# A change to a kernel

A Trainium2 kernel in raw Bass. Each change is traced through the code before it is run; then its result is given, and at the end why.

## The inputs

From the reference program:

~~~python
kernel_name = 'mk_recurrent_d2_jaxref_r8_a1a90c'
~~~

The reference program's inputs, by name, type and shape:

~~~text
L0_attn_x: float32 [4, 1024, 128]
L0_attn_g1: float32 [128]
L0_attn_b1: float32 [128]
L0_attn_Wqkv_a: float32 [128, 384]
L0_attn_bqkv_a: float32 [384]
L0_attn_Wp_a: float32 [128, 128]
L0_attn_bp_a: float32 [128]
L0_attn_Wqkv_s: float32 [128, 384]
L0_attn_bqkv_s: float32 [384]
L0_attn_Wo_s: float32 [128, 128]
L0_attn_bo_s: float32 [128]
L0_attn_Wo: float32 [128, 128]
L0_attn_bo: float32 [128]
L0_attn_gm: float32 [128]
L0_attn_bm: float32 [128]
L0_attn_W1: float32 [128, 512]
L0_attn_b1m: float32 [512]
L0_attn_W2: float32 [512, 128]
L0_attn_b2m: float32 [128]
L0_ffn_W_fc: float32 [512, 128]
L0_ffn_ln_w: float32 [512]
L0_ffn_ln_b: float32 [512]
L0_ffn_W_proj: float32 [128, 512]
L1_attn_wq: float32 [1024, 128]
L1_attn_wk: float32 [1024, 128]
L1_attn_wv: float32 [1024, 128]
L1_attn_wo: float32 [128, 1024]
L1_ffn_w_gate: float32 [352, 128]
L1_ffn_w_up: float32 [352, 128]
L1_ffn_w_down: float32 [128, 352]
~~~

## The kernel

This version passes the check below. Parts that the changes do not touch are left out, as marked.

~~~python
from contextlib import ExitStack
import numpy as np
import concourse.bass as bass
from concourse import mybir
F32 = mybir.dt.float32
F32R = mybir.dt.float32r
BF16 = mybir.dt.bfloat16
I32 = mybir.dt.int32
ALU = mybir.AluOpType
ACT = mybir.ActivationFunctionType
X = mybir.AxisListType.X
NB, L, C = 4, 1024, 128
P = 128
T = L // P
H0, E0 = 16, 8
GR, GH = 4, 4
HH = 2 * GH
H1, E1 = 16, 64
FF, FB = 512, 4
FI = 352
QB = 16
# ... lines 22 to 24 left out
LN_EPS = 1e-5
# ... lines 26 to 32 left out
R_BV, R_BO, R_B2 = 0, 256, 384
R_N = 512
JOBS = (
    [("xaT", "a", 0), ("ks", "a", 1), ("qa", "a", 2), ("ka", "v", 3), ("qs", "a", 1), ("xnT", "v", 0),
     ("v0", "v", 2), ("v1", "v", 3), ("ktok", "a", 0), ("kv", "v", 1),
     ("den", "v", 2), ("inter", "a", 3),
     ("sumT", "a", 0), ("fT_0", "a", 1), ("mixed", "v", 2), ("fT_1", "a", 3), ("fT_2", "a", 0), ("fT_3", "a", 1),
# ... lines 40 to 50 left out
    def __init__(self, sem, per_seq, before=0):
        self.sem, self.per_seq, self.before = sem, per_seq, before
# ... lines 53 to 72 left out
def place_uses():
    size = [1 if name in range(4) else 2 for name in USES]
    last, first_bank = [-4, -3, -2, -1], []
    for u, n in enumerate(size):
        _, at = min((max(last[at:at + n]), at) for at in range(0, 4, n))
        first_bank.append(at)
        last[at:at + n] = [u] * n
    before = []
    last = [u - NU for u in last]
    for u, n in enumerate(size):
        at = first_bank[u]
        before.append(max(last[at:at + n]))
# ... lines 85 to 92 stand in the diff
            return ctx.enter_context(nc.sbuf_tensor(name, shape, dt))
        def sem(name):
            return ctx.enter_context(nc.semaphore(name))
        def sig(name, per_seq, before=0):
            return Signal(sem(name), per_seq, before)
# ... lines 98 to 100 left out
        row = sb("row", [P, R_N])
# ... lines 102 to 121 left out
        xs = sb("xs", [P, T, C])
        xn = sb("xn", [P, T, C])
        xa = sb("xa", [P, T, C])
        tmp = sb("tmp", [P, T, C])
        st = sb("st", [P, 8, T])
        hst = sb("hst", [P, 5, T])
        xnT = sb("xnT", [P, L])
        xaT = sb("xaT", [P, L])
        big = sb("big", [P, 8 * L])
        big0, big1 = big[:, 0:4 * L], big[:, 4 * L:8 * L]
# ... lines 132 to 135 left out
        NQ = T * FI
        work = sb("work", [P, 4 * NQ])
        kaT, qf, kf, z0, z1, z2, z3, interT, ktok_, state_ = (work[:, k * L:(k + 1) * L] for k in range(10))
        ktok, state = (w.rearrange("p (t c) -> p t c", t=T) for w in (ktok_, state_))
        qa_, qz_, qy_, qs_ = (work[:, k * NQ:(k + 1) * NQ] for k in range(4))
        val = sb("val", [P, T, 2 * C])
        rdenT = kaT
        winT = sb("winT", [P, L])
        linT = sb("linT", [P, L])
        sumT = sb("sumT", [P, L])
        x1 = sb("x1", [P, T, C])
        s0 = sb("s0", [P, T, C])
        gate = sb("gate", [P, T, C])
        xc = sumT[:, :].rearrange("p (t c) -> p t c", t=T)
        wnat = x1[:, 0:2 * 3, :].rearrange("p (k t) c -> p k t c", k=2)
        wdn = s0[:, :, :].rearrange("p t c -> p (t c)")[:, 0:FI]
# ... lines 152 to 157 left out
        den = sb("den", [P, 4, GH])
# ... lines 159 to 166 left out
        y_hi, y_lo, x_hi, x_lo = (sb(name, [P, L], F32R)[:, :] for name in ("y_hi", "y_lo", "x_hi", "x_lo"))
        Z = linT[:, :].rearrange("p (t c) -> p t c", t=T)
        pb = [probs[:, k * L:(k + 1) * L] for k in range(4)]
# ... lines 170 to 173 left out
        qfm = [w[:, :, :] for w in (x1, s0, gate)]
        vdiff = interT.rearrange("p (t c) -> p t c", t=T)
        qsc = sb("qsc", [P, 2, NQ // QB])
        hh = big0[:, 0:NQ].rearrange("p (t n) -> p t n", t=T)
        hq = big1[:, 0:NQ].rearrange("p (t n) -> p t n", t=T)
        sg = sb("sg", [P, 2, FI])
        hqT = big0[:, 0:3 * L].rearrange("p (k r) -> p k r", k=3)
# ... lines 181 to 185 left out
        def jflat(name):
            return flat(JOBS[JOB[name]][2])
        def jtiles(name):
            return tiles(JOBS[JOB[name]][2])
# ... lines 190 to 195 left out
        x_in = sig("x_in", 16)
# ... lines 197 to 200 left out
        by_v = sig("drained_by_vector", sum(e == "v" for _, e, _ in JOBS))
        by_a = sig("drained_by_scalar", sum(e == "a" for _, e, _ in JOBS))
        v_own = sem("v_own")
        stat_in = sig("stat_in", 5)
        rstd_out = sig("rstd_out", 5)
        xn_ready = sig("xn_ready", 5)
# ... lines 207 to 212 left out
        win_exp = sig("win_exp", 32)
        win_rden = sig("win_rden", 32)
        win_norm = sig("win_norm", 32)
        win_tr = sig("win_tr", 32)
# ... lines 217 to 222 stand in the diff
        win_out = sig("win_out", T)
        lin_a = sig("lin_a", 32)
        lin_am = sig("lin_am", 32)
        lin_pv = sig("lin_pv", 32)
        lin_out = sig("lin_out", T)
# ... lines 228 to 247 left out
        fsign = sig("fp4_sign", 2)
        fscale = sig("fp4_scale", 1)
# ... lines 250 to 255 left out
        def drained(eng, b, name):
            k = JOB[name]
            eng.wait_ge(*(by_v if JOBS[k][1] == "v" else by_a)(b, drained_count(k)))
        @block.sync
        def _(sp):
# ... lines 261 to 264 left out
            sp.dma_start(row[:, :], rtab.partition_broadcast(P)).then_inc(loaded, 16)
# ... lines 266 to 271 left out
            def load_x(b):
                sp.dma_start(xs[:, :, :], x[b].rearrange("(t p) c -> p t c", p=P)).then_inc(x_in.sem, 16)
            def sequence(b, last):
                sp.wait_ge(*xn_ready(b, 4))
                load_x(b if last else b + 1)
                with sp.Fori(0, H1) as h:
                    sp.wait_ge(t_full, b * (H1 * NT) + h * NT + (2 + T_IDX["B"] + 1))
# ... lines 279 to 284 left out
            with sp.Fori(0, NB - 1) as b:
# ... lines 286 to 288 left out
            sp.wait_ge(*x_in(NB, 16))
            sp.wait_ge(hw_in, 16 * (NB * H1 + 2))
        @block.gpsimd
        def _(pool):
# ... lines 293 to 297 left out
            def rstd(b, k, dst, src):
                pool.wait_ge(*stat_in(b, k + 1))
                pool.tensor_tensor(dst, src, mhalf[:, :], ALU.pow).then_inc(rstd_out.sem, 1)
            def first_norms(b):
                rstd(b, 0, st[:, 3, :], st[:, 2, :])
                rstd(b, 1, st[:, 5, :], st[:, 4, :])
            first_norms(0)
            with pool.Fori(0, NB) as b:
                steps = [0]
                def step(ins):
                    steps[0] += 1
                    ins.then_inc(p_own.sem, 1)
                def link(ins):
                    step(ins)
                    pool.wait_ge(*p_own(b, steps[0]))
# ... lines 313 to 318 stand in the diff
                        pool.wait_ge(*stored(b, 0))
                    if n >= 3:
                        pool.wait_ge(*lin_a(b, 4 * (n - 2)))
                    pool.tensor_tensor(qfm[n % 3], qf[:, n * P:(n + 1) * P].unsqueeze(1).broadcast_to([P, HH, P]),
                                       hmask.unsqueeze(2).broadcast_to([P, HH, P]), ALU.mult)\
                        .then_inc(qfm_ready.sem, 1)
                for s in range(4 * T):
# ... lines 326 to 329 left out
                    pool.tensor_tensor(p[:, :, :], p[:, :, :],
                                       rdn[:, s % 4, :].unsqueeze(2).broadcast_to([P, GH, P]),
# ... lines 332 to 335 left out
                for k in range(3, 5):
                    rstd(b, k, st[:, 3, :], st[:, 2, :])
                first_norms(b + 1)
                b3 = lambda ap: ap.rearrange("p (n q) -> p n q", q=QB)
                scale = lambda k: qsc[:, k, :].unsqueeze(2).broadcast_to([P, NQ // QB, QB])
                pool.wait_ge(*fsign(b, 2))
                pool.wait_ge(*fscale(b, 1))
# ... lines 343 to 345 left out
                def over(k):
                    mid, half_steps = midpoints[k]
                    step(pool.tensor_scalar(z[k % 2], qa_, mid, half_steps, ALU.is_gt, ALU.mult))
                link(pool.tensor_tensor(b3(qa_), b3(qa_), scale(1), ALU.mult))
                step(pool.tensor_tensor(b3(qs_), b3(qs_), scale(0), ALU.mult))
                step(pool.tensor_scalar(qy_, qa_, 0.25, None, ALU.is_gt))
                over(0)
                for k in range(len(midpoints)):
                    pool.wait_ge(*p_own(b, steps[0]))
                    step(pool.tensor_tensor(qy_, qy_, z[k % 2], ALU.add))
# ... lines 356 to 358 left out
                pool.tensor_tensor(hq_, qy_, qs_, ALU.mult).then_inc(hq_ready.sem, 1)
                assert steps[0] == p_own.per_seq, steps
        @block.scalar
        def _(act):
            act.wait_ge(loaded, 16 * 9)
            for dst, src in ((ident_b, C_ID), (causal_b, C_CAUS)):
                act.activation(dst[:, :], cst[:, src:src + P], ACT.Copy).then_inc(set_a, 1)
            for k in range(2):
                act.activation(qs_[:, k * 3 * P:(k + 1) * 3 * P], wnat[:, k, :, :].rearrange("p t c -> p (t c)"),
                               ACT.Sign).then_inc(set_a, 1)
            act.activation(qs_[:, 6 * P:6 * P + FI], wdn[:, :], ACT.Sign).then_inc(set_a, 1)
            act.wait_ge(set_v, 16)
            act.sem_inc(u_free, NU)
            with act.Fori(0, NB) as b:
# ... lines 373 to 375 left out
                act.activation(xaT[:, :], jflat("xaT"), ACT.Identity, bias=vec[:, V_B1:V_B1 + 1],
                               scale=vec[:, V_G1:V_G1 + 1]).then_inc(by_a.sem, 1)
                def features(job, neg_part, pos_part, bias, minus_bias, scale):
                    full(job)
                    act.activation(neg_part[:, :], jflat(job), ACT.Relu, bias=minus_bias, scale=-scale)\
                       .then_inc(feat_neg.sem, 1)
                    act.activation(pos_part[:, :], jflat(job), ACT.Relu, bias=bias, scale=scale).then_inc(by_a.sem, 1)
# ... lines 383 to 386 left out
                for j in range(HH):
                    ins = act.activation(qam[:, 0:T // 2, j, :], jtiles("qa")[:, 0:T // 2, :], ACT.Identity,
                                         bias=bqa_m[:, j:j + 1], scale=hmask_s[:, j:j + 1])
                ins.then_inc(by_a.sem, 1)
                features("qs", z0, z1, bqs_s[:, 0:1], bqs_neg[:, 0:1], WIN_SCALE)
                full("ktok")
                act.activation(ktok[:, :, :], jtiles("ktok"), ACT.Copy).then_inc(by_a.sem, 1)
# ... lines 394 to 399 left out
                for s in range(4 * T):
# ... lines 401 to 406 left out
                    for j in range(GH):
                        ins = act.activation(pr[s % 4][:, j, :], S[:, j, P:2 * P], ACT.Exp,
                                             bias=nmx[:, s % 4, j:j + 1], accum_out=den[:, s % 4, j:j + 1])
# ... lines 410 to 412 left out
                full("inter")
                act.activation(interT[:, P:L], jflat("inter")[:, P:L], ACT.Copy).then_inc(by_a.sem, 1)
# ... lines 415 to 423 left out
                def drain_fT(f):
                    full(f"fT_{f}")
                    act.activation(hidT[:, f, :], jflat(f"fT_{f}"), ACT.Identity,
# ... lines 427 to 429 left out
                act.activation(sumT[:, :], jflat("sumT"), ACT.Identity, bias=bsum[:, 0:1]).then_inc(by_a.sem, 1)
# ... lines 431 to 433 left out
                act.activation(gate[:, :, :], jtiles("ffn"), ACT.Silu).then_inc(by_a.sem, 1)
                full("hT")
                act.activation(xaT[:, :], jflat("hT"), ACT.Identity, bias=vec[:, V_BM:V_BM + 1],
                               scale=vec[:, V_GM:V_GM + 1]).then_inc(by_a.sem, 1)
                for f in range(FB):
                    full(f"w1_{f}")
                    act.activation(h1T[:, f, :], jflat(f"w1_{f}"), ACT.Gelu,
                                   bias=vec[:, V_B1M + f:V_B1M + f + 1]).then_inc(by_a.sem, 1)
                def gate_and_up():
                    for t in range(T):
                        full(f"gu_{t}")
                        if t >= 2:
                            act.wait_ge(*by_v(b, drained_count(JOB[f"gu_{t - 2}"])))
                        act.activation(sg[:, t % 2, :], jflat(f"gu_{t}")[:, 0:FI], ACT.Silu).then_inc(up_done.sem, 1)
                    act.wait_ge(*by_v(b, drained_count(JOB[f"gu_{T - 1}"])))
                    hidden = hh.rearrange("p t n -> p (t n)")
                    act.activation(qa_[:, :], hidden, ACT.Abs)
                    act.activation(qs_[:, :], hidden, ACT.Sign).then_inc(fsign.sem, 1)
                act.wait_ge(*xn_ready(b, 4))
                act.activation(qs_[:, 0:L], xn[:, :, :].rearrange("p t c -> p (t c)"), ACT.Sign)\
                   .then_inc(fsign.sem, 1)
                drained(act, b, "x1T")
                act.activation(x_hi, xnT[:, :], ACT.Copy).then_inc(x_hi_ready.sem, 1)
                def l1_head(i, first):
                    for u, use in enumerate(USES):
                        if use == "Y":
# ... lines 460 to 482 stand in the diff
                    act.activation(hqT[0:n, k, :], jflat(f"hqT_{k}")[0:n, :], ACT.Copy).then_inc(by_a.sem, 1)
                full("down")
                act.activation(gate[:, :, :], jtiles("down"), ACT.Silu).then_inc(by_a.sem, 1)
        @block.vector
        def _(dve):
            own = [0]
            def bc(ap, n):
                return ap.unsqueeze(2).broadcast_to([P, ap.shape[1], n])
            def bcm(ap, n):
                return ap.unsqueeze(1).broadcast_to([P, n, ap.shape[1]])
            def fp4(link, src, dst, sgn, nblk):
                a = qa_[:, 0:nblk * QB]
                z = qz_[:, 0:nblk * QB]
                y = qy_[:, 0:nblk * QB]
                sc, rs = qsc[:, 0, 0:nblk], qsc[:, 1, 0:nblk]
                b3 = lambda ap: ap.rearrange("p (n q) -> p n q", q=QB)
                link(dve.tensor_reduce(sc, b3(src), X, ALU.max, apply_absolute_value=True))
                link(dve.tensor_scalar(sc, sc, 1.0 / 6.0, 1e-12, ALU.mult, ALU.max))
                link(dve.reciprocal(rs, sc))
                link(dve.tensor_tensor(b3(y), b3(src), bc(rs, QB), ALU.mult))
                link(dve.scalar_tensor_tensor(a, y, -1.0, y, ALU.mult, ALU.max))
                link(dve.tensor_scalar(z, a, 5.0, 2.0, ALU.is_gt, ALU.mult))
                link(dve.scalar_tensor_tensor(y, a, 3.5, z, ALU.is_gt, ALU.add))
                link(dve.scalar_tensor_tensor(z, a, 2.5, y, ALU.is_gt, ALU.add))
                link(dve.tensor_scalar(y, z, 2.0, None, ALU.mult))
                link(dve.scalar_tensor_tensor(z, a, 1.75, y, ALU.is_gt, ALU.add))
                link(dve.scalar_tensor_tensor(y, a, 1.25, z, ALU.is_gt, ALU.add))
                link(dve.scalar_tensor_tensor(z, a, 0.75, y, ALU.is_gt, ALU.add))
                link(dve.scalar_tensor_tensor(y, a, 0.25, z, ALU.is_gt, ALU.add))
                link(dve.scalar_tensor_tensor(b3(z), b3(sgn), 0.5, bc(sc, QB), ALU.mult, ALU.mult))
                return dve.tensor_tensor(dst, y, z, ALU.mult)
            def slink(ins):
                own[0] += 1
                ins.then_inc(v_own, 1)
                dve.wait_ge(v_own, own[0])
            dve.wait_ge(loaded, 16 * 9)
            dve.wait_ge(pool_const, 4)
            for k, w in enumerate((W_FC, W_PROJ)):
                dve.tensor_reduce(rsum[:, k:k + 1], wts[:, w:w + FF], X, ALU.add, apply_absolute_value=True)\
                   .then_inc(set_v, 1)
            dve.wait_ge(set_pe, 1)
            slink(dve.tensor_scalar(half[:, 0:2], bank(0)[:, 0:2], 1.0 / (FF * C), 1e-6, ALU.mult, ALU.add))
            slink(dve.tensor_scalar(half[:, 2:4], half[:, 0:2], -0.5, None, ALU.mult))
            slink(dve.tensor_scalar(half[:, 0:2], half[:, 0:2], 0.5, None, ALU.mult))
            for k, w in enumerate((W_FC, W_PROJ)):
                m = wts[:, w:w + FF]
                slink(dve.tensor_scalar(qa_[:, 0:FF], m, half[:, 2 + k:3 + k], None, ALU.is_lt))
                slink(dve.scalar_tensor_tensor(qz_[:, 0:FF], m, half[:, k:k + 1], qa_[:, 0:FF], ALU.is_gt, ALU.subtract))
# ... lines 531 to 538 left out
            dve.tensor_tensor(bsum[:, :], vec[:, V_BPA:V_BPA + 1], vec[:, V_BOS:V_BOS + 1], ALU.add).then_inc(set_v, 1)
            dve.wait_ge(set_a, 5)
            for k in range(2):
                src = wnat[:, k, :, :].rearrange("p t c -> p (t c)")
                fp4(slink, src, src, qs_[:, k * 3 * P:(k + 1) * 3 * P], 3 * P // QB).then_inc(set_v, 1)
                dve.wait_ge(set_v, 17 + k)
            fp4(slink, wdn[:, :], wdn[:, :], qs_[:, 6 * P:6 * P + FI], FI // QB).then_inc(set_v, 1)
# ... lines 546 to 550 left out
                dve.tensor_copy(wdT[0:n, k, :], bank(2 + k)[0:n, 2 * P:3 * P]).then_inc(set_v, 1)
            dve.wait_ge(t_full, 1)
            dve.tensor_copy(G_hi[:, :], bank(4)[:, 0:P]).then_inc(g_hi_ready, 1)
            dve.wait_ge(g_hi_ready, 1)
            dve.tensor_tensor(G_lo[:, :], bank(4)[:, 0:P], G_hi[:, :], ALU.subtract).then_inc(t_free, 1)
# ... lines 556 to 573 stand in the diff
                dve.tensor_scalar(st[:, 4, :], st[:, 7, :], LN_EPS, None, ALU.add).then_inc(stat_in.sem, 1)
# ... lines 575 to 581 stand in the diff
                def link(ins):
                    own[0] += 1
                    ins.then_inc(v_own, 1)
                    dve.wait_ge(v_own, b * V_STEPS + (setup_steps + own[0]))
                def full(name):
                    dve.wait_ge(*filled(b, JOB[name] + 1))
                full("qa")
                for j in range(HH):
                    ins = dve.tensor_scalar(qam[:, T // 2:T, j, :], jtiles("qa")[:, T // 2:T, :],
                                            hmask_s[:, j:j + 1], bqa_m[:, j:j + 1], ALU.mult, ALU.add)
                ins.then_inc(masked_q.sem, 1)
                full("ka")
                dve.tensor_scalar(kaT[:, :], jflat("ka"), vec[:, V_BKA:V_BKA + 1], None, ALU.add)\
                   .then_inc(by_v.sem, 1)
                for k, (pos_part, ee, ff) in enumerate(((z3, z2, kf), (z1, z0, qf))):
                    if k:
                        full("xnT")
                        dve.tensor_copy(xnT[:, :], jflat("xnT")).then_inc(by_v.sem, 1)
                    dve.wait_ge(*feat_exp(b, k + 1))
                    dve.scalar_tensor_tensor(ff[:, :], ee[:, :], 0.0001, pos_part[:, :], ALU.add, ALU.add)\
                       .then_inc(feat.sem, 1)
                for k in range(2):
                    full(f"v{k}")
                    dve.tensor_tensor(val[:, 4 * k:4 * k + 4, :],
                                      jflat(f"v{k}").rearrange("p (t n) -> p t n", n=2 * C),
                                      bcm(row[:, R_BV:R_BV + 2 * C], 4), ALU.add).then_inc(by_v.sem, 1)
                full("kv")
                dve.tensor_tensor(tmp[:, 0:T - 1, :], jtiles("kv")[:, 0:T - 1, :],
                                  bcm(cst[:, C_BLK:C_BLK + P], T - 1), ALU.mult).then_inc(by_v.sem, 1)
                def beside_window(s):
                    if s == 1:
                        drained(dve, b, "kv")
                        link(dve.tensor_copy(state[:, 1, :], tmp[:, 0, :]))
                    if 2 <= s < T:
                        if s > 2:
                            dve.wait_ge(*state_step(b, s - 2))
                        dve.tensor_tensor(state[:, s, :], state[:, s - 1, :], tmp[:, s - 1, :], ALU.add)\
                           .then_inc(state_step.sem, 1)
                    if s == T:
                        dve.wait_ge(*feat(b, 2))
                        link(dve.tensor_tensor_scan(z0[:, :], kf[:, :], kf[:, :], 0.0, ALU.add, ALU.bypass))
# ... lines 623 to 626 left out
                def win_front(s):
                    n = s // 4
                    S = pair[s % 2][:, :, :].rearrange("p a n -> p (a n)").rearrange("p (j k) -> p j k", j=GH)
                    if s < 4:
                        scores_there(s)
                        own[0] += 1
                        dve.memset(poke[:, s:s + 1], 0.0).then_inc(v_own, 1)
                    before = S[:, :, 0:P] if n else bcm(neg[:, :], GH)
                    link(dve.copy_predicated(S[:, :, P:2 * P], bcm(cst[:, C_JGT:C_JGT + P].bitcast(I32), GH), before))
                    dve.tensor_reduce(nmx[:, s % 4, :], S[:, :, P:2 * P], X, ALU.max, negate=True)\
                       .then_inc(win_max.sem, 1)
                def win_recip(s):
                    dve.wait_ge(*win_exp(b, s + 1))
                    dve.reciprocal(rdn[:, s % 4, :], den[:, s % 4, :]).then_inc(win_rden.sem, 1)
                def win_mask(s):
# ... lines 642 to 646 left out
                    dve.tensor_tensor(ptc[s % 3][:, :, :], ptp[s % 3][:, :, :], bcm(cst[:, C_KLE:C_KLE + P], GH),
                                      ALU.mult).then_inc(win_pt.sem, 1)
                def pick(n):
                    link(dve.tensor_tensor(ext[:, :, :], bank(6 + n % 2).rearrange("p (j r) -> p j r", j=GH),
                                           bc(gmask, P), ALU.mult))
                    return ext[:, :, :].rearrange("p j r -> p r j")
                def win_extract(n):
                    dve.wait_ge(*win_pv(b, 4 * n + 4))
                    dve.tensor_reduce(winT[:, n * P:(n + 1) * P], pick(n), X, ALU.add).then_inc(win_out.sem, 1)
# ... lines 656 to 665 left out
                def lin_evac(s):
# ... lines 667 to 669 left out
                    dve.tensor_tensor(am[s % 3][:, :, :], bank(s % 4).rearrange("p (j r) -> p j r", j=GH),
                                      bcm(cst[:, C_KLE:C_KLE + P], GH), ALU.mult).then_inc(lin_am.sem, 1)
                def lin_extract(n):
                    at = slice(n * P, (n + 1) * P)
                    dve.wait_ge(*lin_pv(b, 4 * n + 4))
                    link(dve.tensor_reduce(red[:, :], pick(n), X, ALU.add))
                    src = red
                    if n:
                        link(dve.tensor_tensor(red2[:, :], red[:, :], interT[:, at], ALU.add))
# ... lines 679 to 691 stand in the diff
                        dve.wait_ge(*fc_gelu(b, T))
                        dve.tensor_scalar(hst[:, 1, :], hst[:, 0, :], -1.0 / FF, None, ALU.mult)\
                           .then_inc(hid_mean.sem, 1)
                    if s == 24:
                        dve.wait_ge(*hid_sq(b, 1))
                        dve.tensor_scalar(hst[:, 3, :], hst[:, 2, :], 1.0 / FF, LN_EPS, ALU.mult, ALU.add)\
                           .then_inc(stat_in.sem, 1)
                    if s == 27:
                        dve.wait_ge(*rstd_out(b, 3))
                    if 27 <= s < 27 + T:
                        t = s - 27
# ... lines 703 to 711 stand in the diff
                full("mlp")
                dve.tensor_tensor(s0[:, :, :], jtiles("mlp"), s0[:, :, :], ALU.add).then_inc(by_v.sem, 1)
                drained(dve, b, "ffn")
                drained(dve, b, "mlp")
                link(dve.tensor_tensor(tmp[:, :, :], s0[:, :, :], gate[:, :, :], ALU.mult))
                link(dve.tensor_tensor(x1[:, :, :], tmp[:, :, :], xs[:, :, :], ALU.add))
                center(link, b, 4, x1[:, :, :])
                dve.tensor_tensor(xn[:, :, :], xc[:, :, :], bc(st[:, 3, :], C), ALU.mult).then_inc(xn_ready.sem, 1)
                dve.wait_ge(*xn_ready(b, 4))
                full("x1T")
                dve.tensor_copy(xnT[:, :], jflat("x1T")).then_inc(by_v.sem, 1)
# ... lines 723 to 731 stand in the diff
                    for t in range(T):
                        dve.wait_ge(*up_done(b, t + 1))
                        dve.tensor_tensor(hh[:, t, :], jflat(f"gu_{t}")[:, 512:512 + FI], sg[:, t % 2, :],
                                          ALU.mult).then_inc(by_v.sem, 1)
                    drained(dve, b, f"gu_{T - 1}")
                def l_front(i, k):
                    q = ORDER[k]
                    dve.wait_ge(u_full, i * NU + USE[q] + 1)
                    dve.tensor_reduce(nm1[:, q:q + 1], used(q)[:, 0:(q + 1) * P], X, ALU.max, negate=True)\
                       .then_inc(l_max, 1)
                def l_normalize(i, k):
                    q, w = ORDER[k], (ORDER[k] + 1) * P
                    dve.wait_ge(u_free, i * NU + (NU + USE[q] + 1))
                    dve.reciprocal(rd1[:, q:q + 1], dn1[:, q:q + 1]).then_inc(l_own, 1)
# ... lines 746 to 748 left out
                def l_evac(i, k, first):
                    q = ORDER[k]
                    for g, js in enumerate(groups_of(q)):
# ... lines 752 to 754 left out
                        if pi >= NPT or not first:
                            dve.wait_ge(l_pv, i * NPV + pi - NPT + 1)
                        dve.tensor_copy(pt[pi % NPT][:, 0:len(js), :],
                                        bank(4 + ti % 2).rearrange("p (j r) -> p j r", j=4)[:, 0:len(js), :])\
                           .then_inc(t_free, 1)
                def y_rest(i):
# ... lines 761 to 767 stand in the diff
                    if not first:
# ... lines 769 to 774 stand in the diff
                            n = T_IDX["G"] + 2
                            dve.wait_ge(t_full, i * NT + n + 1)
                            dve.tensor_copy(G_hi[:, :], bank(4 + n % 2)[:, 0:P]).then_inc(g_hi_ready, 1)
                            dve.wait_ge(g_hi_ready, i + 2)
                            dve.tensor_tensor(G_lo[:, :], bank(4 + n % 2)[:, 0:P], G_hi[:, :], ALU.subtract)\
                               .then_inc(t_free, 1)
                        if k == FOLD_AT["B"]:
                            n = T_IDX["B"] + 2
                            dve.wait_ge(t_full, i * NT + n + 1)
                            dve.tensor_copy(Bv[:, :], bank(4 + n % 2)[:, 0:P]).then_inc(t_free, 1)
                        if k >= T_LAG:
                            l_evac(i, k - T_LAG, first)
                        if k:
                            l_normalize(i, k - 1)
# ... lines 789 to 806 stand in the diff
                l_normalize(tail, 7)
                l_evac(tail, 7, False)
                dve.wait_ge(l_pv, (b + 1) * (H1 * NPV))
                dve.tensor_copy(s0[:, :, :], tiles(3)).then_inc(acc_out.sem, 1)
                drained(dve, b, "down")
                dve.wait_ge(*acc_out(b, 1))
                link(dve.tensor_tensor(tmp[:, :, :], s0[:, :, :], gate[:, :, :], ALU.mult))
                dve.tensor_tensor(x1[:, :, :], tmp[:, :, :], x1[:, :, :], ALU.add).then_inc(ready, 1)
                assert own[0] == V_STEPS, own[0]
        @block.tensor
        def _(pe):
# ... lines 818 to 843 left out
            with pe.Fori(0, NB) as b:
                def begin(name):
                    k = before_on_pair(JOB[name])
                    if k is not None:
                        drained(pe, b, JOBS[k][0])
                def end(ins):
                    ins.then_inc(filled.sem, 1)
                def transpose_tiles(name, src):
                    begin(name)
                    for t in range(T):
                        ins = pe.transpose(jtiles(name)[:, t, :], src[:, t, :], ident)
                    end(ins)
                def wide(name, lhsT, rhs):
                    begin(name)
                    for a in range(2):
                        ins = mm(jflat(name)[:, a * 512:(a + 1) * 512], lhsT, rhs[:, a * 512:(a + 1) * 512])
                    end(ins)
                pe.wait_ge(*xn_ready(b, 2))
                transpose_tiles("xaT", xa)
                drained(pe, b, "xaT")
# ... lines 864 to 867 left out
                transpose_tiles("xnT", xn)
                pe.wait_ge(*masked_q(b, 1))
                for k in range(2):
                    begin(f"v{k}")
                    for t in range(4 * k, 4 * k + 4):
                        for a, w in enumerate((W_QKVA, W_QKVS)):
                            at = (t % 4) * 2 * C + a * C
                            ins = mm(jflat(f"v{k}")[:, at:at + C], xaT[:, t * P:(t + 1) * P],
# ... lines 876 to 879 left out
                for t in range(T):
                    ins = pe.transpose(jtiles("ktok")[:, t, :], kf[:, t * P:(t + 1) * P], ident)
                end(ins)
                begin("kv")
                drained(pe, b, "ktok")
                drained(pe, b, "v1")
                for n in range(T - 1):
                    ins = mm(jtiles("kv")[:, n, :], ktok[:, n, :], val[:, n, C:2 * C])
                end(ins)
                for s in range(4 * T + 5):
                    if s == 1:
                        drained(pe, b, "kv")
# ... lines 892 to 934 left out
                    ins = mm(jtiles("inter")[:, n, :], state[:, n, :], qf[:, n * P:(n + 1) * P])
                end(ins)
                for s in range(4 * T + 2):
# ... lines 938 to 947 left out
                    if s < T:
                        if s >= 2:
                            pe.wait_ge(*fc_gelu(b, s - 1))
                        elif s == 0:
                            drained(pe, b, "den")
                            drained(pe, b, "xnT")
                        mm(bank(4 + s % 2), xnT[:, s * P:(s + 1) * P], wfc).then_inc(fc_full.sem, 1)
                    u = s - 2
                    if 0 <= u:
# ... lines 957 to 960 left out
                        elif u == 0:
                            drained(pe, b, "inter")
# ... lines 963 to 966 left out
                for a in range(2):
                    at = slice(a * 512, (a + 1) * 512)
# ... lines 969 to 980 left out
                drained(pe, b, "sumT")
                for t in range(T):
                    ins = mm(jtiles("mixed")[:, t, :], sumT[:, t * P:(t + 1) * P], wts[:, W_O:W_O + C])
# ... lines 984 to 987 left out
                drained(pe, b, "fT_3")
# ... lines 989 to 993 left out
                pe.wait_ge(*xn_ready(b, 3))
                transpose_tiles("hT", xa)
                drained(pe, b, "hT")
# ... lines 997 to 999 left out
                drained(pe, b, "w1_3")
# ... lines 1001 to 1005 left out
                pe.wait_ge(*xn_ready(b, 4))
                transpose_tiles("x1T", xn)
                pe.wait_ge(*x_lo_ready(b, 1))
                drained(pe, b, "mlp")
                drained(pe, b, "w1_1")
                def gate_and_up():
                    pe.wait_ge(*xn_ready(b, 5))
                    transpose_tiles("xqT", xa)
                    drained(pe, b, "xqT")
                    for t in range(T):
                        begin(f"gu_{t}")
                        for k in range(2):
                            ins = mm(jflat(f"gu_{t}")[:, k * 512:k * 512 + FI], xaT[:, t * P:(t + 1) * P],
                                     wgT[:, k, :])
                        end(ins)
                    drained(pe, b, f"gu_{T - 1}")
                def free(i, name):
                    pe.wait_ge(u_free, i * NU + (NU + USE_BEFORE[USE[name]] + 1))
                def three_passes(o, hi, lo, at):
                    mm(o, hi, x_hi[:, at], stop=False)
                    mm(o, hi, x_lo[:, at], start=False, stop=False)
                    return mm(o, lo, x_hi[:, at], start=False)
                def proj_y(i, first):
                    free(i, "Y")
                    pe.wait_ge(t_free, i * NT + (2 if first else T_IDX["G"] + 3 - NT))
                    for a in range(2):
                        at = slice(a * 512, (a + 1) * 512)
                        ins = three_passes(used("Y")[:, at], G_hi[:, :], G_lo[:, :], at)
                    ins.then_inc(u_full, 1)
                def proj_z(i, first):
                    free(i, "Z")
                    pe.wait_ge(t_free, i * NT + (2 if first else T_IDX["B"] + 3 - NT))
                    for t in range(T):
                        at = slice(t * P, (t + 1) * P)
                        ins = mm(used("Z")[:, at], xnT[:, at], Bv[:, :])
                    ins.then_inc(u_full, 1)
                def scores(i, k):
# ... lines 1043 to 1048 left out
                    y = slice(q * P, w)
                    for at in range(0, w, 512):
                        to = max(min(w, at + 512), at + 256)
                        three_passes(S[:, at:to], y_hi[:, y], y_lo[:, y], slice(at, to))
# ... lines 1053 to 1064 left out
                def pv(i, k, first):
# ... lines 1066 to 1068 left out
                    clears = first and q == next(x for x in ORDER if x // 4 == q // 4)
# ... lines 1070 to 1076 left out
                def l1_head(i, first):
                    proj_y(i, first)
                    if not first:
                        transposes(i - 1, 5)
                        pv(i - 1, 4, False)
                        transposes(i - 1, 6)
                    scores(i, 0)
                    if not first:
                        pv(i - 1, 5, False)
                        transposes(i - 1, 7)
                    scores(i, 1)
# ... lines 1088 to 1096 stand in the diff
                            if k == FOLD_AT[name]:
                                fold(i, name)
                        if k >= T_LAG:
# ... lines 1100 to 1109 stand in the diff
                transposes(tail, 6)
                pv(tail, 5, False)
                transposes(tail, 7)
                pv(tail, 6, False)
                pv(tail, 7, False)
                pe.wait_ge(t_free, (b + 1) * (H1 * NT) + 2)
                pe.wait_ge(*hq_ready(b, 1))
                for k in range(3):
                    n = min(P, FI - k * P)
                    begin(f"hqT_{k}")
                    for t in range(T):
                        ins = pe.transpose(jtiles(f"hqT_{k}")[0:n, t, :], hq[:, t, k * P:k * P + n], ident)
                    end(ins)
                begin("down")
                drained(pe, b, "hqT_2")
                pe.wait_ge(*acc_out(b, 1))
                for t in range(T):
                    for k in range(3):
                        n = min(P, FI - k * P)
                        ins = mm(jtiles("down")[:, t, :], hqT[0:n, k, t * P:(t + 1) * P], wdT[0:n, k, :],
                                 start=(k == 0), stop=(k == 2))
                end(ins)
                drained(pe, b, "down")
def kernel(**inputs):
    import concourse.bacc as bacc
    from concourse.bass_utils import run_bass_kernel_spmd
    a = {k.removeprefix("L"): np.asarray(v) for k, v in inputs.items()}
    heads = lambda w: w.reshape(H1, E1, C)
# ... lines 1138 to 1164 left out
    args.append(nc.dram_tensor("out", (NB, L, C), F32, kind="ExternalOutput").ap())
# ... lines 1166 to 1168 left out
~~~

## The check

Each version is built for the chip and then run in the instruction-level simulator with its race detector on. The run must end, and the outputs must be finite and agree with the reference within bounds. A version can fail by a data race, a semaphore race, a deadlock, NaN or inf, wrong values, a read of memory that it has not written, or a refusal by the build. The simulator fills memory that was never written with NaN and refuses most reads of bytes that still belong to an earlier tile. The race detector takes semaphore waits and drains, with what follows from them, as order. Queue order serves between TensorE's matmuls and transposes, except in the row-tile case below; on another engine it does not order a compute instruction's write after an earlier compute instruction's read, whatever the distance. It also counts as data races, when nothing orders them, two engines on one PSUM bank and 32-partition quadrant, reads included; two matmuls from different row tiles of one tiling mode into one bank and quadrant; and two Pool instructions in which different Q7 cores both read or both write the same 16 partitions, the cores being counted from each operand's start partition. A wait on an engine's compute instruction covers its earlier compute instructions. Most reads of SBUF or PSUM bytes last written under another tensor's name are refused, padding included.

## Change 1, to the kernel above

~~~diff
--- before.py
+++ after.py
@@ -85,8 +85,9 @@
         last[at:at + n] = [u] * n
     return first_bank, before
 USE_BANK, USE_BEFORE = place_uses()
+HEADS_PEELED = 4
 HEADS_UNROLLED = 3
-V_STEPS = 109
+V_STEPS = 113
 def program(nc, x, head_w, wtab, vtab, rtab, ctab, w_gate, w_up, w_down, out):
     with ExitStack() as ctx:
         def sb(name, shape, dt=F32):
@@ -217,6 +218,7 @@
         win_pt = sig("win_pt", 32)
         win_pc = sig("win_pc", 32)
         masked_q = sig("masked_q", 1)
+        xb_ready = sig("xb_ready", 1)
         vdiff_ready = sig("vdiff_ready", 1)
         qfm_ready = sig("qfm_ready", T)
         win_pv = sig("win_pv", 32)
@@ -313,6 +315,8 @@
                 drained(pool, b, "v1")
                 pool.tensor_tensor(vdiff[:, 1:T, :], val[:, 1:T, 0:C], val[:, 0:T - 1, 0:C], ALU.subtract)\
                     .then_inc(vdiff_ready.sem, 1)
+                pool.tensor_tensor(xa[:, :, :], xn[:, :, :], row[:, R_BO:R_BO + C].unsqueeze(1)
+                                   .broadcast_to([P, T, C]), ALU.add).then_inc(xb_ready.sem, 1)
                 def mask_queries(n):
                     if n == 0:
                         pool.wait_ge(*feat(b, 2))
@@ -460,23 +464,24 @@
                             act.wait_ge(u_full, i * NU + u + 1)
                             act.activation(y_hi, used("Y"), ACT.Copy, scale=L1_SCALE).then_inc(u_free, 1)
                         elif use == "Z":
-                            if first:
-                                gate_and_up()
                             act.wait_ge(u_full, i * NU + u + 1)
                             if not first:
                                 act.wait_ge(l_pv, i * NPV)
                             act.activation(Z[:, :, :].rearrange("p t c -> p (t c)"), used("Z"), ACT.Copy)\
                                .then_inc(u_free, 1)
+                            if first:
+                                gate_and_up()
                         else:
                             k, w = ORDER.index(use), (use + 1) * P
                             act.wait_ge(l_max, i * T + k + 1)
                             act.activation(pb[k % 4][:, 0:w], used(use)[:, 0:w], ACT.Exp,
                                            bias=nm1[:, use:use + 1], accum_out=dn1[:, use:use + 1])\
                                .then_inc(u_free, 1)
-                l1_head(b * H1, True)
-                with act.Fori(0, (H1 - 1) // HEADS_UNROLLED) as h:
+                for k in range(HEADS_PEELED):
+                    l1_head(b * H1 + k, k == 0)
+                with act.Fori(0, (H1 - HEADS_PEELED) // HEADS_UNROLLED) as h:
                     for k in range(HEADS_UNROLLED):
-                        l1_head(b * H1 + h * HEADS_UNROLLED + (k + 1), False)
+                        l1_head(b * H1 + h * HEADS_UNROLLED + (HEADS_PEELED + k), False)
                 for k in range(3):
                     n = min(P, FI - k * P)
                     full(f"hqT_{k}")
@@ -556,18 +561,25 @@
             dve.wait_ge(t_full, 2)
             dve.tensor_copy(Bv[:, :], bank(5)[:, 0:P]).then_inc(t_free, 1)
             setup_steps = own[0]
+            def center_step(link, src, step):
+                if step == 0:
+                    link(dve.tensor_reduce(st[:, 0, :], src, X, ALU.add))
+                    link(dve.tensor_scalar(st[:, 1, :], st[:, 0, :], -1.0 / C, None, ALU.mult))
+                if step == 1:
+                    link(dve.tensor_tensor(xc[:, :, :], src, bc(st[:, 1, :], C), ALU.add))
+                if step == 2:
+                    link(dve.tensor_tensor(tmp[:, :, :], xc[:, :, :], xc[:, :, :], ALU.mult))
+                if step == 3:
+                    link(dve.tensor_reduce(st[:, 6, :], tmp[:, :, :], X, ALU.add))
+                if step == 4:
+                    dve.tensor_scalar(st[:, 2, :], st[:, 6, :], 1.0 / C, LN_EPS, ALU.mult, ALU.add)\
+                       .then_inc(stat_in.sem, 1)
             def center(link, b, k, src):
-                link(dve.tensor_reduce(st[:, 0, :], src, X, ALU.add))
-                link(dve.tensor_scalar(st[:, 1, :], st[:, 0, :], -1.0 / C, None, ALU.mult))
-                link(dve.tensor_tensor(xc[:, :, :], src, bc(st[:, 1, :], C), ALU.add))
-                link(dve.tensor_tensor(tmp[:, :, :], xc[:, :, :], xc[:, :, :], ALU.mult))
-                link(dve.tensor_reduce(st[:, 6, :], tmp[:, :, :], X, ALU.add))
-                dve.tensor_scalar(st[:, 2, :], st[:, 6, :], 1.0 / C, LN_EPS, ALU.mult, ALU.add)\
-                   .then_inc(stat_in.sem, 1)
+                for step in range(5):
+                    center_step(link, src, step)
                 dve.wait_ge(*rstd_out(b, k + 1))
-            def first_norms(link, b):
-                dve.wait_ge(*x_in(b, 16))
-                center(link, b, 0, xs[:, :, :])
+            def first_norms_end(link, b):
+                dve.wait_ge(*rstd_out(b, 1))
                 dve.tensor_tensor(xn[:, :, :], xc[:, :, :], bc(st[:, 3, :], C), ALU.mult).then_inc(xn_ready.sem, 1)
                 link(dve.tensor_tensor(st[:, 1, :], st[:, 3, :], st[:, 3, :], ALU.mult))
                 link(dve.scalar_tensor_tensor(st[:, 7, :], st[:, 6, :], 1.0 / C, st[:, 1, :], ALU.mult, ALU.mult))
@@ -575,7 +587,9 @@
                 dve.wait_ge(*rstd_out(b, 2))
                 dve.wait_ge(*xn_ready(b, 1))
                 dve.tensor_tensor(xa[:, :, :], xn[:, :, :], bc(st[:, 5, :], C), ALU.mult).then_inc(xn_ready.sem, 1)
-            first_norms(slink, 0)
+            dve.wait_ge(*x_in(0, 16))
+            center(slink, 0, 0, xs[:, :, :])
+            first_norms_end(slink, 0)
             setup_steps = own[0]
             with dve.Fori(0, NB) as b:
                 own[0] = 0
@@ -679,13 +693,18 @@
                         src = red2
                     dve.tensor_tensor(linT[:, at], src[:, :], rdenT[:, at], ALU.mult).then_inc(lin_out.sem, 1)
                 full("den")
-                link(dve.tensor_scalar(z1[:, :], jflat("den"), 1e-6, None, ALU.add))
-                dve.reciprocal(rdenT[:, :], z1[:, :]).then_inc(by_v.sem, 1)
-                drained(dve, b, "den")
-                drained(dve, b, "inter")
+                dve.tensor_scalar(z1[:, :], jflat("den"), 1e-6, None, ALU.add).then_inc(by_v.sem, 1)
                 for s in range(4 * T + 3):
                     if s < 4 * T:
                         lin_evac(s)
+                    if s == 9:
+                        drained(dve, b, "inter")
+                    if s % 4 == 1 and s // 4 < T:
+                        at = slice(s // 4 * P, (s // 4 + 1) * P)
+                        if s == 1:
+                            drained(dve, b, "den")
+                        own[0] += 1
+                        dve.reciprocal(rdenT[:, at], z1[:, at]).then_inc(v_own, 1)
                     if s >= 6 and s % 4 == 2 and s // 4 - 1 < T:
                         lin_extract(s // 4 - 1)
                     if s == 10:
@@ -703,9 +722,9 @@
                         dve.tensor_scalar(hid[:, t, :], hid[:, t, :], hst[:, 1, t:t + 1], hst[:, 4, t:t + 1],
                                           ALU.add, ALU.mult).then_inc(hid_norm.sem, 1)
                 full("mixed")
-                dve.tensor_tensor(tmp[:, :, :], jtiles("mixed"), xn[:, :, :], ALU.add).then_inc(by_v.sem, 1)
+                dve.wait_ge(*xb_ready(b, 1))
+                dve.tensor_tensor(s0[:, :, :], jtiles("mixed"), xa[:, :, :], ALU.add).then_inc(by_v.sem, 1)
                 drained(dve, b, "mixed")
-                link(dve.tensor_tensor(s0[:, :, :], tmp[:, :, :], bcm(row[:, R_BO:R_BO + C], T), ALU.add))
                 center(link, b, 3, s0[:, :, :])
                 dve.tensor_tensor(xa[:, :, :], xc[:, :, :], bc(st[:, 3, :], C), ALU.mult).then_inc(xn_ready.sem, 1)
                 link(dve.tensor_tensor(s0[:, :, :], s0[:, :, :], bcm(row[:, R_B2:R_B2 + C], T), ALU.add))
@@ -723,9 +742,6 @@
                 drained(dve, b, "x1T")
                 dve.wait_ge(*x_hi_ready(b, 1))
                 dve.tensor_tensor(x_lo, xnT[:, :], x_hi, ALU.subtract).then_inc(x_lo_ready.sem, 1)
-                dve.wait_ge(*fsign(b, 1))
-                fp4(link, xn[:, :, :].rearrange("p t c -> p (t c)"), xa[:, :, :].rearrange("p t c -> p (t c)"),
-                    qs_[:, 0:L], L // QB).then_inc(xn_ready.sem, 1)
                 def gate_and_up():
                     full("xqT")
                     dve.tensor_copy(xaT[:, :], jflat("xqT")).then_inc(by_v.sem, 1)
@@ -761,7 +777,22 @@
                     dve.wait_ge(u_free, i * NU + (NU + USE["Y"] + 1))
                     dve.scalar_tensor_tensor(y_lo, used("Y"), L1_SCALE, y_hi, ALU.mult, ALU.subtract)\
                        .then_inc(y_lo_ready, 1)
-                def l1_head(i, first):
+                def beside_heads(s):
+                    sc, rs = qsc[:, 0, :], qsc[:, 1, :]
+                    if s == 4:
+                        link(dve.tensor_reduce(sc, hh.rearrange("p t (n q) -> p (t n) q", q=QB), X, ALU.max,
+                                               apply_absolute_value=True))
+                    if s == 6:
+                        link(dve.tensor_scalar(sc, sc, 1.0 / 6.0, 1e-12, ALU.mult, ALU.max))
+                        link(dve.reciprocal(rs, sc))
+                        dve.tensor_scalar(sc, sc, 0.5, None, ALU.mult).then_inc(fscale.sem, 1)
+                    if s == 8:
+                        dve.wait_ge(*x_in(b + 1, 16))
+                    if 8 <= s < 13:
+                        center_step(link, xs[:, :, :], s - 8)
+                    if s == 15:
+                        first_norms_end(link, b + 1)
+                def l1_head(i, first, n=HEADS_PEELED):
                     if not first:
                         l_evac(i - 1, 5, False)
                     y_rest(i)
@@ -769,6 +800,12 @@
                         l_evac(i - 1, 6, False)
                     for k in range(T):
                         l_front(i, k)
+                        beside_heads(n * T + k)
+                        if first and k == 0:
+                            dve.wait_ge(*fsign(b, 1))
+                            fp4(link, xn[:, :, :].rearrange("p t c -> p (t c)"),
+                                xa[:, :, :].rearrange("p t c -> p (t c)"), qs_[:, 0:L], L // QB)\
+                                .then_inc(xn_ready.sem, 1)
                         if first and k == 1:
                             gate_and_up()
                         if k == FOLD_AT["G"]:
@@ -789,18 +826,11 @@
                         elif not first:
                             l_normalize(i - 1, 7)
                             l_evac(i - 1, 7, False)
-                    if first:
-                        sc, rs = qsc[:, 0, :], qsc[:, 1, :]
-                        link(dve.tensor_reduce(sc, hh.rearrange("p t (n q) -> p (t n) q", q=QB), X, ALU.max,
-                                               apply_absolute_value=True))
-                        link(dve.tensor_scalar(sc, sc, 1.0 / 6.0, 1e-12, ALU.mult, ALU.max))
-                        link(dve.reciprocal(rs, sc))
-                        dve.tensor_scalar(sc, sc, 0.5, None, ALU.mult).then_inc(fscale.sem, 1)
-                        first_norms(link, b + 1)
-                l1_head(b * H1, True)
-                with dve.Fori(0, (H1 - 1) // HEADS_UNROLLED) as h:
+                for k in range(HEADS_PEELED):
+                    l1_head(b * H1 + k, k == 0, k)
+                with dve.Fori(0, (H1 - HEADS_PEELED) // HEADS_UNROLLED) as h:
                     for k in range(HEADS_UNROLLED):
-                        l1_head(b * H1 + h * HEADS_UNROLLED + (k + 1), False)
+                        l1_head(b * H1 + h * HEADS_UNROLLED + (HEADS_PEELED + k), False)
                 tail = (b + 1) * H1 - 1
                 l_evac(tail, 5, False)
                 l_evac(tail, 6, False)
@@ -1088,9 +1118,9 @@
                     if not first:
                         pv(i - 1, 6, False)
                         pv(i - 1, 7, False)
-                    else:
+                    proj_z(i, first)
+                    if first:
                         gate_and_up()
-                    proj_z(i, first)
                     for k in range(2, T):
                         scores(i, k)
                         for name in ("G", "B"):
@@ -1100,10 +1130,11 @@
                             transposes(i, k - T_LAG)
                         if k >= PV_LAG:
                             pv(i, k - PV_LAG, first)
-                l1_head(b * H1, True)
-                with pe.Fori(0, (H1 - 1) // HEADS_UNROLLED) as h:
+                for k in range(HEADS_PEELED):
+                    l1_head(b * H1 + k, k == 0)
+                with pe.Fori(0, (H1 - HEADS_PEELED) // HEADS_UNROLLED) as h:
                     for k in range(HEADS_UNROLLED):
-                        l1_head(b * H1 + h * HEADS_UNROLLED + (k + 1), False)
+                        l1_head(b * H1 + h * HEADS_UNROLLED + (HEADS_PEELED + k), False)
                 tail = (b + 1) * H1 - 1
                 transposes(tail, 5)
                 pv(tail, 4, False)
~~~

### Trace

1. The diff, hunk by hunk:
 - Constants: `HEADS_PEELED = 4` is new; `V_STEPS` goes from 109 to 113.
 - A semaphore `xb_ready`, one per sequence.
 - Pool: `xa = xn + row[R_BO]` after `vdiff`, incrementing `xb_ready`.
 - Scalar: `gate_and_up` moves after the Z copy; four heads peeled.
 - Vector: `center` split into `center_step` 0..4; `first_norms` reduced to `first_norms_end`.
 - Vector setup: explicit `x_in(0, 16)` wait, `center`, `first_norms_end`.
 - Vector `den`: the drain increment moves to the `z1` write; `rdenT` computed in slices inside the linear loop.
 - Vector `mixed`: one add of PSUM and `xa` into `s0`; a linked bias add is gone.
 - Vector: `fp4` of `xn` moves into head 0, k == 0.
 - Vector: `beside_heads(s)` holds the `qsc` work and the next sequence's norms; four heads peeled.
 - Tensor: `proj_z` before `gate_and_up`; four heads peeled.

2. Peeling. (16 - 4) // 3 = 4 loop trips of 3 heads, so heads 4..15 follow peeled heads 0..3. All three engines use `HEADS_PEELED + k`. The tail `(b + 1) * H1 - 1` is unchanged, so no head is lost.

3. Pool's new `xa` write. Earlier reader: the `xaT` transposes. Pool waits `drained(pool, b, "v1")`, and that drain follows matmuls that read `xaT`, which follow `drained(pe, b, "xaT")`. `xn` was published by `xn_ready`. The Vector read of `xa` waits `xb_ready(b, 1)`, and the next write of `xa` comes after `drained(dve, b, "mixed")`. The operands are SBUF tensors on partition 0, which Pool may read. Ordered.

4. Is a `rdenT` slice read before it lands? Slice n is written at s = 4n + 1 with a `v_own` increment and no wait. `lin_extract(n)` runs at s = 4n + 6: slice 0 at 1, read at 6; slice 7 at 29, read at 34. Its `pick(n)` goes through `link`, which waits for `v_own` at the running count, so every earlier reciprocal is included. The Trainium skill (VectorE, the DRAIN section) says same-engine read-after-write needs a semaphore; this wait supplies one. `z1` itself is covered by `drained(dve, b, "den")` at s == 1.

5. The static step counter. `link` waits on `b * V_STEPS + (setup_steps + own[0])`, and the Vector body ends with `assert own[0] == V_STEPS, own[0]`. Does the new constant match? Counting the old body first:
 - `win_front`: 32 links plus 4 `poke` counts = 36.
 - `beside_window`: s == 1 and s == T, 2, giving 38.
 - `win_extract`: 8 `pick` links, giving 46.
 - `lin_extract`: 8 `pick`, 8 `red`, 7 `red2` = 23, giving 69.
 - `z1`: 1, giving 70.
 - `s0` with `R_BO`: 1; `center(…, 3, …)`: 5; `s0` with `R_B2`: 1, giving 77.
 - `tmp` and `x1`: 2; `center(…, 4, …)`: 5, giving 84.
 - `fp4`: 14 links, giving 98.
 - `qsc`: 3, giving 101.
 - `first_norms`: 5 + 2, giving 108.
 - Final `tmp`: 1, giving 109.
 This equals the passing constant exactly, so the left-out lines contribute none.

6. The same count after the change. The window and linear parts stay at 69. `z1` no longer uses `link`: 0. The reciprocals do `own[0] += 1` under `if s % 4 == 1 and s // 4 < T`, with s in range(35): 1, 5, 9, 13, 17, 21, 25, 29, eight counts, giving 77. (33 has 33 // 4 = 8, not below 8.) The `R_BO` link is gone: 0. `center` 5 gives 82, `R_B2` 83, `tmp` and `x1` 85, `center` 90, `fp4` 104.

7. Next, `beside_heads`. It is called with s = 0..31 from the peeled heads, and with s = 32..39 in the loop, where nothing matches. s == 4: 1 link; s == 6: 2 links; giving 107. s = 8..12: 2 + 1 + 1 + 1 + 0 = 5, giving 112. s == 15: 2 links in `first_norms_end`, giving 114. Final `tmp`: 115.

8. Could something have been counted twice or missed? By difference alone: +8 reciprocals, -1 `z1`, -1 `R_BO`, all other links only moved. The net is +6, and 109 + 6 = 115. The peeled heads cannot lower that: `fp4` sits under `first and k == 0`, met once, and each s value occurs once. The diff raises `V_STEPS` by only 4. So `assert own[0] == V_STEPS` meets 115 against 113 while the Vector program is being built, before any instruction runs.

9. Remaining places, briefly. `beside_heads(4)` reads `hh` after `gate_and_up` at k == 1, which ends in `drained(dve, b, f"gu_{T - 1}")`. The `xa` write at s == 15 follows `full("xqT")`, so the transposes have read it. `x_in(b + 1, 16)` at s == 8 is fed by `load_x` after `xn_ready(b, 4)`, and for the last sequence by the repeat load. Pool's `first_norms(b + 1)` precedes its `fsign` and `fscale` waits, and Vector needs neither of those at s == 12 or 15, so no cycle appears there.

10. `proj_z` before `gate_and_up`: Scalar copies Z and then enters `gate_and_up`, matching the Tensor order. Vector publishes `l_max` for k = 0 and 1 before its own `gate_and_up`. The banks of the `gu_` jobs are in left-out lines and cannot be checked.

11. Weighing. The memory accesses traced close, and the unseen banks stay open. The step count does not close: 115 against 113, certain and met at build time ahead of any schedule. The forecast is that the build stops on the kernel's own assertion.

Verdict before the run: the build refuses it (chance of passing: 4 in 100).

### Result

The version deadlocked.

~~~text
DeadlockException: Deadlock detected!
simulate(): machine quiescent with 7 timeline(s) still parked — deadlock:
  Core 0: PL waits for DVE, DVE waits for ACT, ACT waits for PE, PE waits for PL.
  The program has branches, so an instruction said to be still to come may never run.
  Core 0: PL is stuck at I-342 (TensorTensor, kernel.py:302): stat_in (Sem109) is 6 and must be >= 7. DVE I-2217 (TensorScalarPtr, kernel.py:716) adds 1 on each pass of its loop, and DVE is stuck in that loop at I-3970; 3 more instructions would add to it.
  Core 0: DVE is stuck at I-3970 (EventSemaphore, just before kernel.py:843): drained_by_scalar (Sem107) is 17 and must be >= 21. ACT I-413 (Activation, kernel.py:380) adds 1 on each pass of its loop, and ACT is stuck in that loop at I-1310; 20 more instructions would add to it.
  Core 0: ACT is stuck at I-1310 (Activation, kernel.py:488): filled (Sem105) is 35 and must be >= 36. PE I-4017 (Matmult, kernel.py:884) adds 1 on each pass of its loop, and PE is stuck in that loop at I-6926; 38 more instructions would add to it.
  Core 0: PE is stuck at I-6926 (EventSemaphore, just before kernel.py:1152): hq_ready (Sem153) is 0 and must be >= 1. PL I-390 (TensorTensor, kernel.py:363) would add 1, but comes 27 instructions after I-342, where PL is stuck.
  Core 0: SP is stuck at I-7011 (FusedRegOps, just before kernel.py:283): result_ready (Sem160) is 0 and must be >= 1. DVE I-3975 (TensorTensor, kernel.py:844) would add 1, but comes 3 instructions after I-3970, where DVE is stuck.
~~~

## Trying a fix

Pool waits at `rstd(b + 1, 1, ...)` for `stat_in` 7 in sequence 0. Setup gives 2, the body's hidden norm and two `center` calls 3, `beside_heads(12)` 1: 6. The seventh belongs to `first_norms_end` at s == 15, which is never emitted. Change 1 gave Vector's `l1_head` a parameter `n`, but its fold branches assign `n = T_IDX["G"] + 2` and `n = T_IDX["B"] + 2`. After the first fold `n * T + k` is at least 16, so head 1 misses s == 15; the fold is likely at k == 6. Two links vanish, 115 becomes 113, and the assertion passes. Pool then never increments `hq_ready`, on which Tensor, Scalar and Vector hang in turn. A repair needs a head number that the folds leave alone, and the full count. Renaming the parameter touches two lines; no other engine's `l1_head` takes one.

~~~diff
--- before.py
+++ after.py
@@ -88,5 +88,5 @@
 HEADS_PEELED = 4
 HEADS_UNROLLED = 3
-V_STEPS = 113
+V_STEPS = 115
 def program(nc, x, head_w, wtab, vtab, rtab, ctab, w_gate, w_up, w_down, out):
     with ExitStack() as ctx:
@@ -793,5 +793,5 @@
                     if s == 15:
                         first_norms_end(link, b + 1)
-                def l1_head(i, first, n=HEADS_PEELED):
+                def l1_head(i, first, head=HEADS_PEELED):
                     if not first:
                         l_evac(i - 1, 5, False)
@@ -801,5 +801,5 @@
                     for k in range(T):
                         l_front(i, k)
-                        beside_heads(n * T + k)
+                        beside_heads(head * T + k)
                         if first and k == 0:
                             dve.wait_ge(*fsign(b, 1))
~~~

Head 1 now reaches s == 15, so `first_norms_end` supplies the seventh `stat_in`, Pool passes to its quantization and `hq_ready` follows. Its two links lift the count to 115, which the new constant matches. The risk is what never ran, among it the writes of `xn` and `xa` for the next sequence during head 1, and all of sequence 1. Their printed readers are waited for through `fsign`, `full("x1T")` and `full("xqT")`, so a second fault seems unlikely. Chance of passing: 88 in 100.

The patched version passed the check.

The run confirms that head 1 reaches s == 15 and that 115 matches the emitted count; the patched version was not run on a chip. The value of `FOLD_AT` is left out, but the two builds settle that the first fold is at k == 6: 113 against 115 leaves exactly two links missing. `stat_in` at 6 shows that they are those of s == 15, so s == 6 was still reached and `n` was rebound before k == 7. The patch cures the fault, gives up no part of the change and adds no wait beyond those the change intended. The rename and the constant were not tested apart.

## Why change 1 failed

The deciding rule is Python name binding in the printed code: an assignment inside a function rebinds its parameter for every later pass of the loop. Before the change `l1_head(i, first)` had no such parameter, and `first_norms(link, b + 1)` stood directly under `if first:`, so the folds' use of `n` was harmless. A chip would hang too: the Trainium skill, on debugging hangs, lists unsatisfiable semaphore waits as a cause (not run).

The trace in hindsight. Step 7 went wrong: "It is called with s = 0..31 from the peeled heads". It assumed that `n` keeps the head number through the loop over k. The same function prints `n = T_IDX["G"] + 2` as an unchanged line a few lines below `beside_heads(n * T + k)`. Its range "s = 32..39 in the loop" is false at k == 7 for the same reason, though nothing matches there either.

Step 8 repeated the assumption with "each s value occurs once". Its 115 is the intended count, which the patched version's constant confirms, but not the count that the failing version emits. The assertion held there, and the build completed.

Step 9 was false in treating s == 15 as reached and in finding that "no cycle appears there". Step 11 and the verdict rest on the assertion fault of step 8, which occurred in neither version.

To carry over. When a change passes a loop or head number into a long function under a short name, search the unchanged body for reassignments of that name before enumerating the values. A step count that misses a constant by exactly one block's links suggests that block is never emitted.
